# A change to a kernel

A Trainium2 kernel in Tile. Each change is traced through the code before it is run; then its result is given, and at the end why.

## The inputs

The reference program's inputs, by name, type and shape:

~~~text
x: float32 [64, 32, 256]
ctx_512: float32 [64, 257, 128]
L0_xattn_Wq: float32 [256, 1024]
L0_xattn_Wk: float32 [128, 1024]
L0_xattn_Wv: float32 [128, 1024]
L0_xattn_Wo: float32 [1024, 256]
L0_xattn_bo: float32 [256]
L0_attn_Wq: float32 [256, 256]
L0_attn_bq: float32 [256]
L0_attn_Wk: float32 [256, 256]
L0_attn_bk: float32 [256]
L0_attn_Wv: float32 [256, 256]
L0_attn_bv: float32 [256]
L0_attn_Wo: float32 [256, 256]
L0_attn_bo: float32 [256]
L0_attn_nrope_freq: float32 [1]
L0_ffn_Wr: float32 [8, 256]
L0_ffn_br: float32 [8]
L0_ffn_Wl1: float32 [8, 256, 1024]
L0_ffn_bl1: float32 [8, 1024]
L0_ffn_Wl2: float32 [8, 512, 256]
L0_ffn_bl2: float32 [8, 256]
L0_ffn_biases_N: float32 [8]
~~~

## The kernel

This version passes the check below.

~~~python
import math
from contextlib import ExitStack
import concourse.bass as bass
import concourse.tile as tile
from concourse import mybir
from concourse.masks import make_identity
from concourse._compat import with_exitstack
FP = mybir.dt.float32
U32 = mybir.dt.uint32
AF = mybir.ActivationFunctionType
ALU = mybir.AluOpType
AX = mybir.AxisListType
PSUM = bass.MemoryType.PSUM
P = 128
D = 256
TOK = 2048
NT = TOK // P
SEQ = 32
NB = 64
KVD = 128
M = 257
MC = 2
ML = MC * P
XH = 16
HD = 64
AH = 4
NE = 8
HID = 512
CAP = TOK
RW = D + NE + 1
NBK = (2 * TOK) // P + NE - 1
W1LEN = 2 * 2 * HID + 8
W2LEN = 4 * D
WBUF = 3
EPS = 1e-5
BASE = 10000.0
MIN_L = 1.0 - 17 / 100.0
SDT_L = (BASE - MIN_L * BASE) * 2.0
ANGLE = 2.0 * math.pi / (SEQ - 1)
QK_SCALE = HD**-0.5
@with_exitstack
def block_kernel(
    ctx: ExitStack,
    tc: tile.TileContext,
    x: bass.AP,
    ctx_t: bass.AP,
    ctx_a: bass.AP,
    ctx_last: bass.AP,
    xwq_t: bass.AP,
    xwk_t: bass.AP,
    xwv_t: bass.AP,
    xwo: bass.AP,
    xbo: bass.AP,
    awqkv: bass.AP,
    abqkv: bass.AP,
    awo: bass.AP,
    abo: bass.AP,
    freq: bass.AP,
    wr_t: bass.AP,
    br: bass.AP,
    bias_n: bass.AP,
    wall1: bass.AP,
    wall2: bass.AP,
    b2: bass.AP,
    out: bass.AP,
):
    nc = tc.nc
    SP = mybir.EngineType.SP
    ctx.enter_context(tc.manual_schedule(engines={SP}))
    const = ctx.enter_context(tc.tile_pool(name="const", bufs=1))
    ps = ctx.enter_context(tc.tile_pool(name="ps", bufs=3, space=PSUM))
    copies = [0]
    def evacuate(dst, src):
        copies[0] += 1
        if copies[0] % 2:
            nc.vector.tensor_copy(dst, src)
        else:
            nc.scalar.copy(dst, src)
    ident = const.tile([P, P], FP, name="ident")
    make_identity(nc, ident)
    minus_half = const.tile([P, 1], FP, name="minus_half")
    nc.gpsimd.memset(minus_half, -0.5)
    zero = const.tile([P, 1], FP, name="zero")
    nc.gpsimd.memset(zero, 0.0)
    half_pi = const.tile([P, 1], FP, name="half_pi")
    nc.gpsimd.memset(half_pi, math.pi / 2)
    expert_id = const.tile([P, NE], FP, name="expert_id")
    nc.gpsimd.iota(
        expert_id, [[1, NE]], base=0, channel_multiplier=0, allow_small_or_imprecise_dtypes=True
    )
    def load(dst, src):
        nc.sync.dma_start(out=dst, in_=src)
    xs = [const.tile([P, D], FP, name=f"x{t}") for t in range(NT)]
    xbo_bc = const.tile([P, D], FP, name="xbo_bc")
    w_qk = const.tile([P, XH, 2, KVD], FP, name="w_qk")
    w_vo = const.tile([P, XH, D], FP, name="w_vo")
    attn = ExitStack()
    kvp = attn.enter_context(tc.tile_pool(name="kv", bufs=2))
    def load_context(t):
        kvT = kvp.tile([P, 4, M], FP, tag="kvT", name=f"kvT{t}")
        kvA = kvp.tile([P, 4, MC, KVD], FP, tag="kvA", name=f"kvA{t}")
        load(kvT, ctx_t[:, 4 * t : 4 * t + 4, :])
        load(kvA, ctx_a[:, 4 * t : 4 * t + 4, :, :])
        return kvT, kvA
    setup = ExitStack()
    raw = setup.enter_context(tc.tile_pool(name="raw", bufs=1))
    xwq_sb = raw.tile([P, XH // 2, D], FP, name="xwq_sb")
    xwk_sb = raw.tile([P, XH // 2, KVD], FP, name="xwk_sb")
    xwv_sb = raw.tile([P, XH // 2, KVD], FP, name="xwv_sb")
    xwo_sb = raw.tile([P, XH // 2, D], FP, name="xwo_sb")
    load(xwq_sb, xwq_t.rearrange("(c p) k -> p c k", p=P))
    load(xwk_sb, xwk_t.rearrange("(c p) k -> p c k", p=P))
    for t in range(2):
        load(xs[t], x[t * P : (t + 1) * P, :])
    load(xwv_sb, xwv_t.rearrange("(c p) k -> p c k", p=P))
    load(xwo_sb, xwo.rearrange("(c p) k -> p c k", p=P))
    context0 = load_context(0)
    last_sb = const.tile([P, NB], FP, name="last_sb")
    load(last_sb, ctx_last)
    load(xbo_bc, xbo.partition_broadcast(P))
    for h in range(XH):
        c, r = h // 2, (h % 2) * HD
        pq = ps.tile([P, 2, KVD], FP, tag="s", name=f"pq{h}")
        for k in range(2):
            nc.tensor.matmul(
                pq[:, k, :],
                xwq_sb[r : r + HD, c, k * P : (k + 1) * P],
                xwk_sb[r : r + HD, c, :],
                start=True,
                stop=True,
            )
        if h % 2:
            nc.vector.tensor_scalar_mul(w_qk[:, h, :, :], pq, QK_SCALE)
        else:
            nc.scalar.mul(w_qk[:, h, :, :], pq, QK_SCALE)
    for h in range(XH):
        c, r = h // 2, (h % 2) * HD
        pv = ps.tile([P, D], FP, tag="t", name=f"pv{h}")
        nc.tensor.matmul(
            pv, xwv_sb[r : r + HD, c, :], xwo_sb[r : r + HD, c, :], start=True, stop=True
        )
        evacuate(w_vo[:, h, :], pv)
    u_last = tc.dram_tile([4, NB * 4, D], FP, name="u_last")
    u_sb = raw.tile([P, XH // 2, D], FP, name="u_sb")
    for c in range(XH // 2):
        pu = ps.tile([P, D], FP, tag="t", name=f"pu{c}")
        for r in range(2):
            nc.tensor.matmul(
                pu[r * NB : (r + 1) * NB, :], last_sb, w_vo[:, 2 * c + r, :],
                start=True, stop=True,
            )
        evacuate(u_sb[:, c, :], pu)
    for h4 in range(4):
        r = h4 % 2 * NB
        load(
            u_last[h4].rearrange("(s g) d -> s g d", g=4),
            u_sb[r : r + NB, :, :].rearrange("p (g i) d -> p g i d", i=2)[:, :, h4 // 2, :],
        )
    setup.close()
    awqkv_sb = const.tile([P, 2, 3 * D], FP, name="awqkv_sb")
    awo_sb = const.tile([P, 2, D], FP, name="awo_sb")
    abqkv_bc = const.tile([P, 3 * D], FP, name="abqkv_bc")
    abo_bc = const.tile([P, D], FP, name="abo_bc")
    wr_sb = const.tile([P, 2, NE], FP, name="wr_sb")
    br_bc = const.tile([P, NE], FP, name="br_bc")
    bn_bc = const.tile([P, NE], FP, name="bn_bc")
    b2_sb = const.tile([NE, D], FP, name="b2_sb")
    base = const.tile([P, 1], FP, name="base")
    load(base, freq.partition_broadcast(P))
    load(awqkv_sb, awqkv.rearrange("(c p) k -> p c k", p=P))
    load(abqkv_bc, abqkv.partition_broadcast(P))
    load(awo_sb, awo.rearrange("(c p) k -> p c k", p=P))
    load(abo_bc, abo.partition_broadcast(P))
    load(wr_sb, wr_t.rearrange("(c p) k -> p c k", p=P))
    load(br_bc, br.partition_broadcast(P))
    load(bn_bc, bias_n.partition_broadcast(P))
    load(b2_sb, b2)
    cos = const.tile([P, 1, 16], FP, name="cos")
    sin = const.tile([P, 1, 16], FP, name="sin")
    with tc.tile_pool(name="rope", bufs=1) as rp:
        pos = rp.tile([P, 1], FP, name="pos")
        for s in range(P // SEQ):
            nc.gpsimd.iota(
                pos[s * SEQ : (s + 1) * SEQ, :],
                [[0, 1]],
                base=0,
                channel_multiplier=1,
                allow_small_or_imprecise_dtypes=True,
            )
        expo = rp.tile([P, 16], FP, name="expo")
        nc.gpsimd.iota(
            expo, [[-1, 16]], base=0, channel_multiplier=0, allow_small_or_imprecise_dtypes=True
        )
        expo16 = rp.tile([P, 16], FP, name="expo16")
        nc.vector.tensor_scalar(expo16, expo, 1.0 / 16.0, None, ALU.mult)
        sig = rp.tile([P, 1], FP, name="sig")
        nc.scalar.activation(sig, base, AF.Sigmoid, bias=zero)
        base2 = rp.tile([P, 1], FP, name="base2")
        nc.vector.tensor_scalar(base2, sig, SDT_L, MIN_L * BASE, ALU.mult, ALU.add)
        base16 = rp.tile([P, 16], FP, name="base16")
        nc.vector.tensor_copy(base16, base2.to_broadcast([P, 16]))
        inv_freq = rp.tile([P, 16], FP, name="inv_freq")
        nc.gpsimd.tensor_tensor(inv_freq, base16, expo16, ALU.pow)
        ang = rp.tile([P, 16], FP, name="ang")
        nc.vector.tensor_scalar(ang, inv_freq, pos, ANGLE, ALU.mult, ALU.mult)
        s4 = rp.tile([P, 16], FP, name="s4")
        c4 = rp.tile([P, 16], FP, name="c4")
        nc.scalar.activation(s4, ang, AF.Sin, bias=zero, scale=0.25)
        nc.scalar.activation(c4, ang, AF.Sin, bias=half_pi, scale=-0.25)
        s2 = rp.tile([P, 16], FP, name="s2")
        c2 = rp.tile([P, 16], FP, name="c2")
        nc.vector.scalar_tensor_tensor(s2, s4, 2.0, c4, ALU.mult, ALU.mult)
        nc.vector.tensor_mul(c2, s4, s4)
        nc.vector.tensor_scalar(c2, c2, -2.0, 1.0, ALU.mult, ALU.add)
        nc.vector.scalar_tensor_tensor(sin[:, 0, :], s2, 2.0, c2, ALU.mult, ALU.mult)
        nc.vector.tensor_mul(s4, s2, s2)
        nc.vector.tensor_scalar(cos[:, 0, :], s4, -2.0, 1.0, ALU.mult, ALU.add)
    routed = tc.dram_tile([NE * CAP, RW], FP, name="routed")
    diag = [const.tile([P, AH, P], FP, name=f"diag{i}") for i in range(2)]
    for d in diag:
        nc.gpsimd.memset(d, 0.0)
    u_ring = [const.tile([P, D], FP, name=f"u{i}") for i in range(3)]
    p_last = [
        [const.tile([P, 32], FP, name=f"p_last{i}_{b}") for b in range(4)] for i in range(2)
    ]
    for u in u_ring:
        nc.gpsimd.memset(u, 0.0)
    for ring in p_last:
        for p in ring:
            nc.gpsimd.memset(p, 0.0)
    def iota(shape, pattern, base, by_partition, name):
        it = const.tile([P] + shape, FP, name=name)
        nc.gpsimd.iota(
            it,
            pattern,
            base=base,
            channel_multiplier=by_partition,
            allow_small_or_imprecise_dtypes=True,
        )
        return it
    ones = const.tile([P, P], FP, name="ones")
    nc.gpsimd.memset(ones, 1.0)
    before = iota([P], [[1, P]], 0, -1, "before")
    nc.vector.tensor_scalar(before, before, 0.0, None, ALU.is_gt)
    region = iota([1, NE], [[0, 1], [CAP, NE]], 0, 0, "region")
    expert_id2 = iota([2, NE], [[0, 2], [1, NE]], 0, 0, "expert_id2")
    upto = iota([NE, NE], [[1, NE], [-1, NE]], 0, 0, "upto")
    nc.vector.tensor_scalar(upto, upto, 0.0, None, ALU.is_ge)
    blk = iota([NBK, NE], [[1, NBK], [0, NE]], 0, 0, "blk")
    blk_expert = iota([NBK, NE], [[0, NBK], [1, NE]], 0, 0, "blk_expert")
    blk1 = iota([NBK, 1], [[1, NBK], [0, 1]], 0, 0, "blk1")
    row = iota([1], [[0, 1]], 0, 1, "row")
    minus_spare = iota([1], [[0, 1]], -TOK, -1, "minus_spare")
    token = iota([NT], [[P, NT]], 0, 1, "token")
    seen = const.tile([P, NE], FP, name="seen")
    nc.gpsimd.memset(seen, 0.0)
    none = const.tile([P, 1, RW], FP, name="none")
    nc.gpsimd.memset(none, 0.0)
    load(out[TOK : TOK + P, :], none[:, 0, :D])
    with attn:
        qp = attn.enter_context(tc.tile_pool(name="q", bufs=3))
        pp = attn.enter_context(tc.tile_pool(name="p", bufs=3))
        ptp = attn.enter_context(tc.tile_pool(name="pt", bufs=2))
        wk = attn.enter_context(tc.tile_pool(name="wk", bufs=2))
        sm = attn.enter_context(tc.tile_pool(name="sm", bufs=4))
        def normed(t, name, xn=None):
            st = sm.tile([P, 6], FP, tag="st", name=f"st{name}{t}")
            mv = sm.tile([P, 2], FP, tag="mv", name=f"mv{name}{t}")
            nc.vector.bn_stats(st, xs[t])
            nc.vector.bn_aggr(mv, st)
            ve = sm.tile([P, 1], FP, tag="ve", name=f"ve{name}{t}")
            nc.vector.tensor_scalar(ve, mv[:, 1:2], EPS, None, ALU.add)
            rstd = sm.tile([P, 1], FP, tag="rstd", name=f"rstd{name}{t}")
            nc.gpsimd.tensor_tensor(rstd, ve, minus_half, ALU.pow)
            if xn is None:
                xn = wk.tile([P, D], FP, tag="xn", name=f"xn{name}{t}")
            nc.vector.tensor_scalar(xn, xs[t], mv[:, 0:1], rstd, ALU.subtract, ALU.mult)
            return xn
        def transposed(dst, src, n, name):
            pt = ps.tile([P, n, P], FP, tag="t", name=f"tr{name}")
            for k in range(n):
                nc.tensor.transpose(pt[:, k, :], src[:, k * P : (k + 1) * P], ident)
            evacuate(dst, pt)
        def load_last(t):
            for h4 in range(4):
                load(
                    u_ring[t % 3][h4 * 32 : h4 * 32 + 16, :],
                    u_last[h4, 16 * t : 16 * t + 16, :],
                )
        queries = {}
        def cross_queries(c):
            xqT = wk.tile([P, 2, 2 * P], FP, tag="xqT", name=f"xqT{c}")
            for j in range(2):
                t = 2 * c + j
                xn = normed(t, "q")
                transposed(xqT[:, :, j * P : (j + 1) * P], xn, 2, f"q{t}")
            qs = [qp.tile([P, 4, XH, SEQ], FP, tag="q", name=f"q{2 * c + j}") for j in range(2)]
            for j in range(2):
                queries[2 * c + j] = qs[j]
            yield
            for h in range(XH):
                pq = ps.tile([P, 2 * P], FP, tag="a", bufs=2, name=f"pq{c}_{h}")
                for k in range(2):
                    nc.tensor.matmul(
                        pq, w_qk[:, h, k, :], xqT[:, k, :], start=(k == 0), stop=(k == 1)
                    )
                for j in range(2):
                    evacuate(
                        qs[j][:, :, h, :],
                        pq[:, j * P : (j + 1) * P].rearrange("p (b n) -> p b n", n=SEQ),
                    )
                if h % 2:
                    yield
        def cross_probs(t, b, kvT):
            qb = queries[t][:, b, :, :].rearrange("p h n -> p (h n)")
            sums = sm.tile([P, 4], FP, tag="sums", name=f"sums{t}_{b}")
            pr = pp.tile([P, 4, M], FP, tag="pr", name=f"pr{t}_{b}")
            for g in range(4):
                s = ps.tile([P, M], FP, tag="s", name=f"s{t}_{b}_{g}")
                nc.tensor.matmul(
                    s, qb[:, g * P : (g + 1) * P], kvT[:, b, :], start=True, stop=True
                )
                nmx = sm.tile([P, 1], FP, tag="nmx", name=f"nmx{t}_{b}_{g}")
                nc.vector.tensor_reduce(nmx, s, AX.X, ALU.max, negate=True)
                nc.scalar.activation(
                    pr[:, g, :], s, AF.Exp, bias=nmx, accum_out=sums[:, g : g + 1]
                )
            inv = sm.tile([P, 4], FP, tag="inv", name=f"inv{t}_{b}")
            nc.vector.reciprocal(inv, sums)
            for g in range(4):
                nc.vector.tensor_scalar(
                    pr[:, g, :ML], pr[:, g, :ML], inv[:, g : g + 1], None, ALU.mult
                )
            last = p_last[t % 2][b]
            nc.vector.tensor_tensor(last[:, 4 * b : 4 * b + 4], pr[:, :, ML], inv, ALU.mult)
            return pr
        def probs_transposed(t, b, pr, lastT):
            pts = []
            for j in range(MC):
                tp = ps.tile([P, 4 * P], FP, tag="t", name=f"tp{t}_{b}_{j}")
                for g in range(4):
                    nc.tensor.transpose(
                        tp[:, g * P : (g + 1) * P], pr[:, g, j * P : (j + 1) * P], ident
                    )
                pt = ptp.tile([P, 4 * P], FP, tag=f"pt{j}", name=f"pt{t}_{b}_{j}")
                if j == 0:
                    nc.vector.tensor_copy(pt, tp)
                else:
                    nc.scalar.copy(pt, tp)
                pts.append(pt)
            nc.vector.transpose(lastT[:, b, :], p_last[t % 2][b])
            return pts
        def cross_mix(t, b, pts, kvA, cT):
            pa = ps.tile([P, 4 * P], FP, tag="a", bufs=2, name=f"pa{t}_{b}")
            for j in range(MC):
                nc.tensor.matmul(
                    pa, kvA[:, b, j, :], pts[j], start=(j == 0), stop=(j == MC - 1)
                )
            nc.vector.tensor_copy(cT[:, :, b, :], pa.rearrange("p (h n) -> p h n", n=SEQ))
        def cross_output(t, cT, lastT, ut):
            xb = wk.tile([P, D], FP, tag="xb", name=f"xb{t}")
            nc.gpsimd.tensor_tensor(xb, xs[t], xbo_bc, ALU.add)
            po = ps.tile([P, D], FP, tag="a", bufs=2, name=f"po{t}")
            for h in range(XH):
                nc.tensor.matmul(
                    po,
                    cT[:, h, :, :].rearrange("p b n -> p (b n)"),
                    w_vo[:, h, :],
                    start=(h == 0),
                    stop=False,
                )
            nc.tensor.matmul(
                po, lastT.rearrange("p b n -> p (b n)"), ut, start=False, stop=True
            )
            nc.vector.tensor_tensor(xs[t], po, xb, ALU.add)
        def self_attention(t):
            xn = normed(t, "s")
            xaT = wk.tile([P, 2, P], FP, tag="xaT", name=f"xaT{t}")
            transposed(xaT, xn, 2, f"s{t}")
            yield
            qkv = wk.tile([P, 3 * D], FP, tag="qkv", name=f"qkv{t}")
            for lo, hi in ((0, 512), (512, 768)):
                pq = ps.tile([P, hi - lo], FP, tag="a", bufs=2, name=f"pqkv{t}_{lo}")
                for k in range(2):
                    nc.tensor.matmul(
                        pq, xaT[:, k, :], awqkv_sb[:, k, lo:hi], start=(k == 0), stop=(k == 1)
                    )
                nc.vector.tensor_tensor(qkv[:, lo:hi], pq, abqkv_bc[:, lo:hi], ALU.add)
            heads = qkv[:, : 2 * D].rearrange("p (h d) -> p h d", d=HD)
            x1, x2 = heads[:, :, 32:48], heads[:, :, 48:64]
            cb, sb = cos.to_broadcast([P, 2 * AH, 16]), sin.to_broadcast([P, 2 * AH, 16])
            x1s = wk.tile([P, 2 * AH, 16], FP, tag="x1s", name=f"x1s{t}")
            x2s = wk.tile([P, 2 * AH, 16], FP, tag="x2s", name=f"x2s{t}")
            nc.vector.tensor_tensor(x1s, x1, sb, ALU.mult)
            nc.vector.tensor_tensor(x2s, x2, sb, ALU.mult)
            nc.vector.tensor_tensor(x1, x1, cb, ALU.mult)
            nc.vector.tensor_tensor(x2, x2, cb, ALU.mult)
            nc.vector.tensor_tensor(x1, x1, x2s, ALU.subtract)
            nc.vector.tensor_tensor(x2, x2, x1s, ALU.add)
            yield
            qkT = wk.tile([P, 4, P], FP, tag="qkT", name=f"qkT{t}")
            transposed(qkT, qkv, 4, f"qk{t}")
            yield
            sc = wk.tile([P, 2, 2, SEQ], FP, tag="sc", name=f"sc{t}")
            mx = sm.tile([P, 2, 2, 1], FP, tag="amx", name=f"amx{t}")
            for par in range(2):
                pss = ps.tile([P, 2, SEQ], FP, tag="s", name=f"pss{t}_{par}")
                r = par * HD
                for hh in range(2):
                    for b in range(4):
                        nc.tensor.matmul(
                            pss[b * SEQ : (b + 1) * SEQ, hh, :],
                            qkT[r : r + HD, hh, b * SEQ : (b + 1) * SEQ],
                            qkT[r : r + HD, 2 + hh, b * SEQ : (b + 1) * SEQ],
                            start=True,
                            stop=True,
                        )
                nc.vector.tensor_reduce(mx[:, par, :, :], pss, AX.X, ALU.max)
                nc.vector.tensor_tensor(
                    sc[:, par, :, :],
                    pss,
                    mx[:, par, :, :].to_broadcast([P, 2, SEQ]),
                    ALU.subtract,
                )
            scf = sc.rearrange("p a h s -> p (a h) s")
            pr = wk.tile([P, AH, SEQ], FP, tag="apr", name=f"apr{t}")
            nc.scalar.activation(pr, scf, AF.Exp, bias=zero, scale=QK_SCALE)
            sums = sm.tile([P, AH, 1], FP, tag="asums", name=f"asums{t}")
            nc.vector.tensor_reduce(sums, pr, AX.X, ALU.add)
            inv = sm.tile([P, AH, 1], FP, tag="ainv", name=f"ainv{t}")
            nc.vector.reciprocal(inv, sums)
            nc.vector.tensor_tensor(pr, pr, inv.to_broadcast([P, AH, SEQ]), ALU.mult)
            dg = diag[t % 2]
            for b in range(4):
                r = slice(b * SEQ, (b + 1) * SEQ)
                nc.vector.transpose(dg[r, :, r], pr[r, :, :])
            yield
            pot = ps.tile([P, 2, P], FP, tag="a", bufs=2, name=f"pot{t}")
            for h in range(AH):
                par, hh = h % 2, h // 2
                nc.tensor.matmul(
                    pot[par * HD : (par + 1) * HD, hh, :],
                    qkv[:, 2 * D + h * HD : 2 * D + (h + 1) * HD],
                    dg[:, par * 2 + hh, :],
                    start=True,
                    stop=True,
                )
            oT = wk.tile([P, 2, P], FP, tag="oT", name=f"oT{t}")
            evacuate(oT, pot)
            yield
            xb = wk.tile([P, D], FP, tag="xb", name=f"axb{t}")
            nc.gpsimd.tensor_tensor(xb, xs[t], abo_bc, ALU.add)
            po = ps.tile([P, D], FP, tag="a", bufs=2, name=f"apo{t}")
            for k in range(2):
                nc.tensor.matmul(po, oT[:, k, :], awo_sb[:, k, :], start=(k == 0), stop=(k == 1))
            nc.vector.tensor_tensor(xs[t], po, xb, ALU.add)
        def route(t):
            xr = wk.tile([P, RW], FP, tag="xr", name=f"xr{t}")
            normed(t, "r", xr[:, 0:D])
            nc.gpsimd.tensor_copy(xr[:, RW - 1 : RW], token[:, t : t + 1])
            xT = wk.tile([P, 2, P], FP, tag="xrT", name=f"xrT{t}")
            transposed(xT, xr, 2, f"r{t}")
            yield
            pr = ps.tile([P, NE], FP, tag="s", name=f"pr{t}")
            for k in range(2):
                nc.tensor.matmul(pr, xT[:, k, :], wr_sb[:, k, :], start=(k == 0), stop=(k == 1))
            sc = sm.tile([P, NE], FP, tag="rsc", name=f"rsc{t}")
            nc.vector.tensor_tensor(sc, pr, br_bc, ALU.add)
            sel = sm.tile([P, NE], FP, tag="rsel", name=f"rsel{t}")
            nc.vector.tensor_tensor(sel, sc, bn_bc, ALU.add)
            top = sm.tile([P, 8], FP, tag="rtop", name=f"rtop{t}")
            nc.vector.max(top, sel)
            idx = sm.tile([P, 8], U32, tag="ridx", name=f"ridx{t}")
            nc.vector.max_index(idx, top, sel)
            idf = sm.tile([P, 2, 1], FP, tag="ridf", name=f"ridf{t}")
            nc.vector.tensor_copy(idf[:, :, 0], idx[:, 0:2])
            two = sm.tile([P, 2, NE], FP, tag="rtwo", name=f"rtwo{t}")
            nc.vector.tensor_tensor(
                two, expert_id2, idf.to_broadcast([P, 2, NE]), ALU.is_equal
            )
            both = sm.tile([P, NE], FP, tag="rboth", name=f"rboth{t}")
            nc.vector.tensor_tensor(both, two[:, 0, :], two[:, 1, :], ALU.add)
            nmx = sm.tile([P, 1], FP, tag="rnmx", name=f"rnmx{t}")
            nc.vector.tensor_reduce(nmx, sc, AX.X, ALU.max, negate=True)
            ex = sm.tile([P, NE], FP, tag="rex", name=f"rex{t}")
            nc.scalar.activation(ex, sc, AF.Exp, bias=nmx)
            nc.vector.tensor_tensor(ex, ex, both, ALU.mult)
            tot = sm.tile([P, 1], FP, tag="rtot", name=f"rtot{t}")
            nc.vector.tensor_reduce(tot, ex, AX.X, ALU.add)
            inv = sm.tile([P, 1], FP, tag="rinv", name=f"rinv{t}")
            nc.vector.reciprocal(inv, tot)
            ew = xr[:, D : D + NE]
            nc.vector.tensor_scalar(ew, ex, inv, None, ALU.mult)
            yield
            pk = ps.tile([P, NE], FP, tag="s", name=f"pk{t}")
            nc.tensor.matmul(pk, before, both, start=True, stop=False)
            nc.tensor.matmul(pk, ones, seen, start=False, stop=True)
            at = sm.tile([P, 1, NE], FP, tag="rat", name=f"rat{t}")
            nc.vector.tensor_tensor(at[:, 0, :], pk, region[:, 0, :], ALU.add)
            nc.vector.tensor_tensor(seen, seen, both, ALU.add)
            nc.vector.tensor_tensor(two, two, at.to_broadcast([P, 2, NE]), ALU.mult)
            slot = sm.tile([P, 2], FP, tag="rslot", name=f"rslot{t}")
            nc.vector.tensor_reduce(slot, two, AX.X, ALU.add)
            slots = sm.tile([P, 2], U32, tag="rslots", name=f"rslots{t}")
            nc.vector.tensor_copy(slots, slot)
            for k in range(2):
                nc.gpsimd.indirect_dma_start(
                    out=routed[:, :],
                    out_offset=bass.IndirectOffsetOnAxis(ap=slots[:, k : k + 1], axis=0),
                    in_=xr,
                    in_offset=None,
                )
            pw = ps.tile([NE, P], FP, tag="t", name=f"pw{t}")
            nc.tensor.transpose(pw, ew, ident)
            ewT = sm.tile([NE, P], FP, tag="rewT", bufs=2, name=f"rewT{t}")
            nc.vector.tensor_copy(ewT, pw)
            yield
            pb = ps.tile([P, D], FP, tag="a", bufs=2, name=f"pb{t}")
            nc.tensor.matmul(pb, ewT, b2_sb, start=True, stop=True)
            nc.vector.tensor_tensor(xs[t], pb, xs[t], ALU.add)
            nc.sync.dma_start(out=out[t * P : (t + 1) * P, :], in_=xs[t])
        def rest(t, cT, lastT, ut):
            cross_output(t, cT, lastT, ut)
            yield
            yield from self_attention(t)
            yield
            yield from route(t)
        kvs = {0: context0}
        for _ in cross_queries(0):
            pass
        seqs = [(t, b) for t in range(NT) for b in range(4)]
        probs = cross_probs(0, 0, kvs[0][0])
        behind, ahead = iter(()), iter(())
        for n, (t, b) in enumerate(seqs):
            if b == 0:
                cT = wk.tile([P, XH, 4, SEQ], FP, tag="cT", name=f"cT{t}")
                lastT = wk.tile([P, 4, SEQ], FP, tag="lastT", name=f"lastT{t}")
                if t + 1 < NT:
                    kvs[t + 1] = load_context(t + 1)
                if t % 2 == 0 and t + 2 < NT:
                    for j in (t + 2, t + 3):
                        load(xs[j], x[j * P : (j + 1) * P, :])
                if t % 2 == 1 and t + 1 < NT:
                    ahead = cross_queries((t + 1) // 2)
            if b == 2:
                load_last(t)
            if b == 3:
                for _ in ahead:
                    pass
            if n < NE:
                load(
                    routed[n * CAP : (n + 1) * CAP, :].rearrange("(p r) c -> p r c", p=P),
                    none.to_broadcast([P, CAP // P, RW]),
                )
            now = probs
            if n + 1 < len(seqs):
                t1, b1 = seqs[n + 1]
                probs = cross_probs(t1, b1, kvs[t1][0])
            next(behind, None)
            next(ahead, None)
            pts = probs_transposed(t, b, now, lastT)
            next(behind, None)
            next(ahead, None)
            cross_mix(t, b, pts, kvs[t][1], cT)
            next(behind, None)
            next(ahead, None)
            if b == 3:
                for _ in behind:
                    pass
                behind = rest(t, cT, lastT, u_ring[t % 3])
        for _ in behind:
            pass
    with ExitStack() as ffn:
        tb = ffn.enter_context(tc.tile_pool(name="tb", bufs=1))
        xp = ffn.enter_context(tc.tile_pool(name="xp", bufs=5))
        gp = ffn.enter_context(tc.tile_pool(name="gp", bufs=2))
        def small(shape, name, dt=FP):
            return tb.tile([P] + shape, dt, name=name)
        def over_blocks(op, a, b, name):
            by = small([NBK, NE], name + "_by")
            nc.vector.tensor_tensor(by, a, b, op)
            total = small([NBK, 1], name)
            nc.vector.tensor_reduce(total, by, AX.X, ALU.add)
            return by, total
        pc = ps.tile([P, NE], FP, tag="s", name="pc")
        nc.tensor.matmul(pc, ones, seen, start=True, stop=True)
        count = small([1, NE], "count")
        nc.vector.tensor_copy(count[:, 0, :], pc)
        rounded = small([NE], "rounded", U32)
        nc.vector.tensor_scalar(rounded, count[:, 0, :], float(P - 1), None, ALU.add)
        whole = small([NE], "whole", U32)
        nc.vector.tensor_scalar(whole, rounded, 7, None, ALU.logical_shift_right)
        nb = small([1, NE], "nb")
        nc.vector.tensor_copy(nb[:, 0, :], whole)
        nbs = small([NE, NE], "nbs")
        nc.vector.tensor_tensor(nbs, upto, nb.to_broadcast([P, NE, NE]), ALU.mult)
        last = small([1, NE], "last")
        nc.vector.tensor_reduce(last[:, 0, :], nbs, AX.X, ALU.add)
        wide = [P, NBK, NE]
        past, eb = over_blocks(ALU.is_ge, blk, last.to_broadcast(wide), "eb")
        _, begin = over_blocks(ALU.mult, past, nb.to_broadcast(wide), "begin")
        mine = small([NBK, NE], "mine")
        nc.vector.tensor_tensor(mine, blk_expert, eb.to_broadcast(wide), ALU.is_equal)
        _, many = over_blocks(ALU.mult, mine, count.to_broadcast(wide), "many")
        ebf, beginf, manyf, blkf = (a[:, :, 0] for a in (eb, begin, many, blk1))
        place = small([NBK], "place")
        nc.vector.tensor_tensor(place, blkf, beginf, ALU.subtract)
        nc.vector.tensor_scalar(place, place, float(P), row, ALU.mult, ALU.add)
        valid = small([NBK], "valid")
        nc.vector.tensor_tensor(valid, place, manyf, ALU.is_lt)
        spare = small([NBK], "spare")
        nc.vector.tensor_scalar(spare, valid, 1.0, minus_spare, ALU.subtract, ALU.mult)
        meta = small([3, NBK], "meta", U32)
        top = small([NBK], "top")
        nc.vector.tensor_tensor(top, blkf, beginf, ALU.subtract)
        nc.vector.tensor_scalar(top, top, float(P), None, ALU.mult)
        nc.vector.scalar_tensor_tensor(top, ebf, float(CAP), top, ALU.mult, ALU.add)
        nc.vector.tensor_scalar(meta[:, 0, :], top, float(NE * CAP - P), None, ALU.min)
        nc.vector.tensor_scalar(meta[:, 1, :], ebf, float(NE - 1), None, ALU.min)
        other = small([NBK], "other")
        nc.vector.tensor_tensor(other[:, WBUF:], ebf[:, WBUF:], ebf[:, :-WBUF], ALU.not_equal)
        nc.gpsimd.memset(other[:, :WBUF], 1.0)
        nc.vector.scalar_tensor_tensor(
            meta[:, 2, :], ebf, float(NE), other, ALU.is_lt, ALU.mult
        )
        w1buf = [tb.tile([P, W1LEN], FP, name=f"w1buf{i}") for i in range(WBUF)]
        w2buf = [tb.tile([P, W2LEN], FP, name=f"w2buf{i}") for i in range(WBUF)]
        def number(k, b, most):
            return nc.values_load(
                meta[0:1, k, b : b + 1],
                engines=[SP],
                min_val=0,
                max_val=most,
                skip_runtime_bounds_check_because="formed from counts that bound it",
            )
        def weights(dst, src, b, e, fresh):
            nc.sync.dma_start(
                out=dst[b % WBUF],
                in_=src[bass.ds(e * P, P), :],
                cond=fresh > 0,
            )
        def gathered(b):
            xg = xp.tile([P, RW], FP, tag="xg", name=f"xg{b}")
            nc.sync.dma_start(
                out=xg, in_=routed[bass.ds(number(0, b, NE * CAP - P), P), :]
            )
            return xg
        def prepared(b, xg):
            pt = ps.tile([P, 2, P], FP, tag="a", bufs=2, name=f"pxT{b}")
            for k in range(2):
                nc.tensor.transpose(pt[:, k, :], xg[:, k * P : (k + 1) * P], ident)
            xT = xp.tile([P, 2, P], FP, tag="bxT", name=f"bxT{b}")
            nc.scalar.copy(xT, pt)
            gates = xp.tile([P, NE], FP, tag="gates", name=f"gates{b}")
            nc.vector.tensor_tensor(gates, xg[:, D : D + NE], mine[:, b, :], ALU.mult)
            gate = xp.tile([P, 1], FP, tag="gate", name=f"gate{b}")
            nc.vector.tensor_reduce(gate, gates, AX.X, ALU.add)
            to = xp.tile([P, 1], U32, tag="to", name=f"to{b}")
            nc.vector.tensor_tensor(to, xg[:, RW - 1 : RW], spare[:, b : b + 1], ALU.add)
            return xT, gate, to
        B1 = 4 * HID
        def hidden(b, xT):
            w = w1buf[b % WBUF]
            pa = ps.tile([P, 4, P], FP, tag="s", name=f"pa{b}")
            pb = ps.tile([P, 4, P], FP, tag="t", name=f"pb{b}")
            for half, dst in enumerate((pa, pb)):
                for j in range(4):
                    for k in range(2):
                        lo = k * 2 * HID + (half * 4 + j) * P
                        nc.tensor.matmul(
                            dst[:, j, :], w[:, lo : lo + P], xT[:, k, :],
                            start=(k == 0), stop=(k == 1),
                        )
            sa = gp.tile([P, 4, P], FP, tag="sa", name=f"sa{b}")
            g = gp.tile([P, 4, P], FP, tag="g", name=f"g{b}")
            for j in range(4):
                nc.scalar.activation(
                    sa[:, j, :], pa[:, j, :], AF.Silu, bias=w[:, B1 + j : B1 + j + 1]
                )
            for j in range(4):
                nc.vector.scalar_tensor_tensor(
                    g[:, j, :], pb[:, j, :], w[:, B1 + 4 + j : B1 + 5 + j], sa[:, j, :],
                    ALU.add, ALU.mult,
                )
            return g
        def combined(b, g, gate, to):
            w = w2buf[b % WBUF]
            py = ps.tile([P, D], FP, tag="a", bufs=2, name=f"py{b}")
            for j in range(4):
                nc.tensor.matmul(
                    py, g[:, j, :], w[:, j * D : (j + 1) * D],
                    start=(j == 0), stop=(j == 3),
                )
            y = gp.tile([P, D], FP, tag="y", name=f"y{b}")
            nc.vector.tensor_scalar(y, py, gate, None, ALU.mult)
            nc.gpsimd.indirect_dma_start(
                out=out[:, :],
                out_offset=bass.IndirectOffsetOnAxis(ap=to[:, 0:1], axis=0),
                in_=y,
                in_offset=None,
                compute_op=ALU.add,
            )
        ready, gs, xgs, experts = {}, {}, {}, {}
        with tc.manual_schedule(engines={mybir.EngineType.PE}):
            for b in range(-2, NBK + 3):
                if b + 2 < NBK:
                    xgs[b + 2] = gathered(b + 2)
                if 0 <= b < NBK:
                    experts[b] = number(1, b, NE - 1), number(2, b, 1)
                    weights(w1buf, wall1, b, *experts[b])
                if 0 <= b - 1 < NBK:
                    ready[b - 1] = prepared(b - 1, xgs.pop(b - 1))
                if 0 <= b - 2 < NBK:
                    gs[b - 2] = hidden(b - 2, ready[b - 2][0])
                if 0 <= b - 3 < NBK:
                    _, gate, to = ready.pop(b - 3)
                    combined(b - 3, gs.pop(b - 3), gate, to)
                if 0 <= b < NBK:
                    weights(w2buf, wall2, b, *experts.pop(b))
def kernel(**inputs):
    import numpy as np
    import concourse.bacc as bacc
    from concourse.bass_utils import run_bass_kernel_spmd
    a = {k: np.asarray(v) for k, v in inputs.items()}
    ctx512 = a["ctx_512"]
    def by_row(name, n):
        w = a[f"L0_ffn_{name}"].reshape(NE, n, P, -1)
        return w.transpose(0, 2, 1, 3).reshape(NE * P, -1)
    laid = {
        "x": a["x"].reshape(TOK, D),
        "ctx_t": ctx512.transpose(2, 0, 1),
        "ctx_a": ctx512[:, :ML].reshape(NB, MC, P, KVD).transpose(2, 0, 1, 3),
        "ctx_last": ctx512[:, ML].T,
        "xwq_t": a["L0_xattn_Wq"].T,
        "xwk_t": a["L0_xattn_Wk"].T,
        "xwv_t": a["L0_xattn_Wv"].T,
        "xwo": a["L0_xattn_Wo"],
        "xbo": a["L0_xattn_bo"],
        "awqkv": np.concatenate([a[f"L0_attn_W{n}"] for n in "qkv"], axis=1),
        "abqkv": np.concatenate([a[f"L0_attn_b{n}"] for n in "qkv"]),
        "awo": a["L0_attn_Wo"],
        "abo": a["L0_attn_bo"],
        "freq": a["L0_attn_nrope_freq"],
        "wr_t": a["L0_ffn_Wr"].T,
        "br": a["L0_ffn_br"],
        "bias_n": a["L0_ffn_biases_N"],
        "wall1": np.concatenate([by_row("Wl1", 2), by_row("bl1", 8)], axis=1),
        "wall2": by_row("Wl2", 4),
        "b2": a["L0_ffn_bl2"],
    }
    nc = bacc.Bacc("TRN2", target_bir_lowering=False, num_devices=1)
    arrays, args = {}, []
    for name, v in laid.items():
        v = np.ascontiguousarray(v)
        arrays[f"in_{name}"] = v
        args.append(
            nc.dram_tensor(
                f"in_{name}", v.shape, mybir.dt.from_np(v.dtype), kind="ExternalInput"
            ).ap()
        )
    args.append(nc.dram_tensor("out_x", (TOK + P, D), FP, kind="ExternalOutput").ap())
    with tile.TileContext(nc) as tc:
        block_kernel(tc, *args)
    r = run_bass_kernel_spmd(nc, [arrays], core_ids=[0])
    return r.results[0]["out_x"][:TOK].reshape(NB, SEQ, D)
~~~

## The check

Each version is built for the chip and then run in the instruction-level simulator with its race detector on. The run must end, and the outputs must be finite and agree with the reference within bounds. A version can fail by a data race, a semaphore race, a deadlock, NaN or inf, wrong values, a read of memory that it has not written, or a refusal by the build. The simulator fills memory that was never written with NaN and refuses most reads of bytes that still belong to an earlier tile. Tile gives a tile its slot at its first write; tiles of one tag take their slots in the order in which the code first writes them, while other ready work may be reordered; a deadlock over slots is found when the kernel is built.

## Change 1, to the kernel above

~~~diff
--- before.py
+++ after.py
@@ -256,6 +256,8 @@
     nc.gpsimd.memset(seen, 0.0)
     none = const.tile([P, 1, RW], FP, name="none")
     nc.gpsimd.memset(none, 0.0)
+    for e in range(NE):
+        load(routed[e * CAP : e * CAP + P, :], none[:, 0, :])
     load(out[TOK : TOK + P, :], none[:, 0, :D])
     with attn:
         qp = attn.enter_context(tc.tile_pool(name="q", bufs=3))
@@ -547,11 +549,6 @@
             if b == 3:
                 for _ in ahead:
                     pass
-            if n < NE:
-                load(
-                    routed[n * CAP : (n + 1) * CAP, :].rearrange("(p r) c -> p r c", p=P),
-                    none.to_broadcast([P, CAP // P, RW]),
-                )
             now = probs
             if n + 1 < len(seqs):
                 t1, b1 = seqs[n + 1]
@@ -603,20 +600,27 @@
         nc.vector.tensor_tensor(mine, blk_expert, eb.to_broadcast(wide), ALU.is_equal)
         _, many = over_blocks(ALU.mult, mine, count.to_broadcast(wide), "many")
         ebf, beginf, manyf, blkf = (a[:, :, 0] for a in (eb, begin, many, blk1))
+        first = small([NBK], "first")
+        nc.vector.tensor_tensor(first, blkf, beginf, ALU.subtract)
+        nc.vector.tensor_scalar(first, first, float(P), None, ALU.mult)
+        start = small([NBK], "start")
+        nc.vector.tensor_scalar(start, manyf, float(P), 0.0, ALU.subtract, ALU.max)
+        nc.vector.tensor_tensor(start, start, first, ALU.min)
         place = small([NBK], "place")
-        nc.vector.tensor_tensor(place, blkf, beginf, ALU.subtract)
-        nc.vector.tensor_scalar(place, place, float(P), row, ALU.mult, ALU.add)
+        nc.vector.tensor_scalar(place, start, row, None, ALU.add)
         valid = small([NBK], "valid")
         nc.vector.tensor_tensor(valid, place, manyf, ALU.is_lt)
+        nc.vector.tensor_tensor(first, place, first, ALU.is_ge)
+        nc.vector.tensor_tensor(valid, valid, first, ALU.mult)
         spare = small([NBK], "spare")
         nc.vector.tensor_scalar(spare, valid, 1.0, minus_spare, ALU.subtract, ALU.mult)
         meta = small([3, NBK], "meta", U32)
-        top = small([NBK], "top")
-        nc.vector.tensor_tensor(top, blkf, beginf, ALU.subtract)
-        nc.vector.tensor_scalar(top, top, float(P), None, ALU.mult)
-        nc.vector.scalar_tensor_tensor(top, ebf, float(CAP), top, ALU.mult, ALU.add)
-        nc.vector.tensor_scalar(meta[:, 0, :], top, float(NE * CAP - P), None, ALU.min)
-        nc.vector.tensor_scalar(meta[:, 1, :], ebf, float(NE - 1), None, ALU.min)
+        expert = small([NBK], "expert")
+        nc.vector.tensor_scalar(expert, ebf, float(NE - 1), None, ALU.min)
+        nc.vector.tensor_copy(meta[:, 1, :], expert)
+        nc.vector.scalar_tensor_tensor(
+            meta[:, 0, :], expert, float(CAP), start, ALU.mult, ALU.add
+        )
         other = small([NBK], "other")
         nc.vector.tensor_tensor(other[:, WBUF:], ebf[:, WBUF:], ebf[:, :-WBUF], ALU.not_equal)
         nc.gpsimd.memset(other[:, :WBUF], 1.0)
@@ -653,12 +657,15 @@
             nc.scalar.copy(xT, pt)
             gates = xp.tile([P, NE], FP, tag="gates", name=f"gates{b}")
             nc.vector.tensor_tensor(gates, xg[:, D : D + NE], mine[:, b, :], ALU.mult)
-            gate = xp.tile([P, 1], FP, tag="gate", name=f"gate{b}")
-            nc.vector.tensor_reduce(gate, gates, AX.X, ALU.add)
-            to = xp.tile([P, 1], U32, tag="to", name=f"to{b}")
-            nc.vector.tensor_tensor(to, xg[:, RW - 1 : RW], spare[:, b : b + 1], ALU.add)
-            return xT, gate, to
+            nc.vector.tensor_reduce(gate[:, b : b + 1], gates, AX.X, ALU.add)
+            nc.vector.scalar_tensor_tensor(
+                to[:, b : b + 1], xg[:, RW - 1 : RW], valid[:, b : b + 1], spare[:, b : b + 1],
+                ALU.mult, ALU.add,
+            )
+            return xT
         B1 = 4 * HID
+        gate = small([NBK], "gate")
+        to = small([NBK], "to", U32)
         def hidden(b, xT):
             w = w1buf[b % WBUF]
             pa = ps.tile([P, 4, P], FP, tag="s", name=f"pa{b}")
@@ -683,7 +690,7 @@
                     ALU.add, ALU.mult,
                 )
             return g
-        def combined(b, g, gate, to):
+        def combined(b, g):
             w = w2buf[b % WBUF]
             py = ps.tile([P, D], FP, tag="a", bufs=2, name=f"py{b}")
             for j in range(4):
@@ -691,11 +698,11 @@
                     py, g[:, j, :], w[:, j * D : (j + 1) * D],
                     start=(j == 0), stop=(j == 3),
                 )
-            y = gp.tile([P, D], FP, tag="y", name=f"y{b}")
-            nc.vector.tensor_scalar(y, py, gate, None, ALU.mult)
+            y = gp.tile([P, D], FP, tag="y", bufs=4, name=f"y{b}")
+            nc.vector.tensor_scalar(y, py, gate[:, b : b + 1], None, ALU.mult)
             nc.gpsimd.indirect_dma_start(
                 out=out[:, :],
-                out_offset=bass.IndirectOffsetOnAxis(ap=to[:, 0:1], axis=0),
+                out_offset=bass.IndirectOffsetOnAxis(ap=to[:, b : b + 1], axis=0),
                 in_=y,
                 in_offset=None,
                 compute_op=ALU.add,
@@ -711,10 +718,9 @@
                 if 0 <= b - 1 < NBK:
                     ready[b - 1] = prepared(b - 1, xgs.pop(b - 1))
                 if 0 <= b - 2 < NBK:
-                    gs[b - 2] = hidden(b - 2, ready[b - 2][0])
+                    gs[b - 2] = hidden(b - 2, ready.pop(b - 2))
                 if 0 <= b - 3 < NBK:
-                    _, gate, to = ready.pop(b - 3)
-                    combined(b - 3, gs.pop(b - 3), gate, to)
+                    combined(b - 3, gs.pop(b - 3))
                 if 0 <= b < NBK:
                     weights(w2buf, wall2, b, *experts.pop(b))
 def kernel(**inputs):
~~~

### Trace

1. The hunks, in order.
- Hunk 1: eight loads zero only rows `e*CAP .. e*CAP+127` of DRAM `routed`, from `none[:, 0, :]`, shape [128, 265].
- Hunk 2: removes the loads that zeroed all 2048 rows of each expert region.
- Hunk 3: new `tb` tiles `first`, `start`, `expert`, each [128, 39]; `place`, `valid`, `meta[:, 0, :]`, `meta[:, 1, :]` are formed anew; `top` goes.
- Hunk 4: `gate` and `to` become single [128, 39] `tb` tiles written one column per block; `to` becomes token × valid + spare.
- Hunks 5 and 6: `combined` reads column `b` of `gate` and `to`; tag `y` gets 4 slots.
- Hunk 7: `ready` holds only `xT`, popped at `hidden`.

2. Which rows of `routed` are now written? `slot` is `pk + region`, where `pk` counts earlier tokens for that expert, so expert e with count c gets rows e·2048 .. e·2048+c−1 from the scatters. With hunk 1 the written set per expert is rows 0 .. max(c,128)−1. Everything above is NaN. The counts sum to 4096 and each is at most 2048. NBK = 32 + 8 − 1 = 39.

3. Order of zeroing and scatter. The removed loads wrote `routed` before the scatter of `route(0)` in program order; the new loads also come before it. Both are DMAs on the tile `routed`, a `tc.dram_tile`, and the scatter names `out=routed[:, :]`, which overlaps the zeroed rows, so the write-after-write wait carries over. The eight loads touch disjoint rows. `none` is set by the `memset` on the line above them.

4. Real blocks: does a gather stay inside written rows? `first = (blk − begin)·128`, `start = min(max(many − 128, 0), first)`, gather offset `expert·2048 + start`, 128 rows.
- c = 500, nb = (500+127)>>7 = 4. Block 0: first 0, start min(372,0) = 0, rows 0..127. Block 2: first 256, start 256, rows 256..383. Block 3: first 384, start 372, rows 372..499. All are below 500.
- c = 512: last block first 384, start 384, rows 384..511.
- c = 50: nb 1, start max(−78,0) = 0, rows 0..127; rows 50..127 hold the zeros of hunk 1.
- c = 0: nb 0, no block is assigned to it.
In general start + 127 ≤ max(c−128,0) + 127 = max(c,128) − 1, the written set of step 2. The `ALU.max` and `ALU.min` lines close it.

5. Idle blocks. Sum of nb lies between 32 and 39. For a block at or past the total, `past` is all ones, eb = 8, `mine` is all zero, many = 0, begin = total. first ≥ 0, so start = min(0, first) = 0; expert = min(8,7) = 7; offset 14336, rows 14336..14463, written by the e = 7 load of hunk 1 or by scatters. For real blocks first is also non-negative, since begin sums nb over the experts already past. The largest offset is 7·2048 + 1920 = 16256, equal to `NE * CAP - P` in `number(0, b, ...)`. The values are whole numbers under 2^24, exact in fp32.

6. Does the slid last block count a token twice? `valid = (place < many) · (place ≥ first)`. For c = 500, block 3: place = 372..499, valid for 384..499 only; rows 372..383 belong to block 2, where place 256..383 is all valid. Each token row is valid in exactly one block. `tensor_tensor(first, place, first, ALU.is_ge)` overwrites `first` element for element; its earlier reader, the `min` into `start`, precedes it and is a tracked dependency. The last reader, the multiply into `valid`, wants the mask. `meta[:, 0, :]` uses `start`, which is not overwritten.

7. Where do invalid rows land? spare = (valid − 1)·minus_spare, with minus_spare = −2048 − p: 0 when valid, 2048 + p otherwise. An invalid row may now carry a real token number, for instance 700. The old sum would give 2748 + p, beyond the 2176 rows of `out`. The new line computes `xg[:, RW-1:RW] · valid + spare`, giving 0 + 2048 + p, range 2048..2175. The token value is finite by step 4, so the product with 0 is 0. The Trainium skill, DMA: Bandwidth & Descriptors, states that scatter indices must be unique within one DMA: valid rows of one expert hold distinct tokens below 2048, spare rows differ by p.

8. Can spare rows turn NaN? They start as zeros from `load(out[TOK : TOK + P, :], ...)`. Duplicated rows now add real finite outputs there, and the host drops them by `[:TOK]`. Idle blocks have gate 0 through `mine`, and finite `xg`. Their weight loads are skipped, but buffers 0..2 were loaded at blocks 0..2, where `other` is 1 and eb < 8 because the total is at least 32. So y is 0 × finite.

9. Operands. The new `scalar_tensor_tensor` has two [128,1] SBUF tensors and a pointer scalar, all fp32 from partition 0, with a U32 output; the Trainium skill, VectorE: DVE Perf Modes, restricts differing start partitions, and these agree. `place` uses `row` as one pointer scalar. Column slices start at byte 4b, aligned for 4-byte types. `to[:, b:b+1]` as an index operand is one U32 per partition at a column offset, the form of `slots[:, k:k+1]`. `gate` and `to` are assigned after `prepared` is defined but before the loop calls it, so the closure resolves.

10. Shared `gate` and `to`. Trip b = 1 writes column 0; trip 3 writes column 2, then `combined(0)` reads column 0. Trip 39 writes column 38, trip 41 reads it. Every column is written two trips before its read and never rewritten. If Tile tracked the whole tile, the write of column 3 in trip 4 would wait for scatter 0. That scatter needs `y0`, whose VectorE instruction is earlier in program order, so no cycle forms.

11. Slots. `y` with 4 slots lets `y4` wait on scatter 0 instead of `y2`. The scatters still accumulate into `out[:, :]` as tracked writes of one tensor; the Trainium skill's DMA page warns that accumulating DMAs to the same bytes need a completion wait, and that dependency comes from the destination, not the slot count. Two slots already allowed two scatters in flight otherwise. `bxT` is written in trip b+1 and read in trip b+2, two live of five. Growth is 2 KiB for `y` and under 1 KiB for small tiles, in a phase after the attention pools are released.

12. Weighing. No fault was followed to a failure. The riskiest new access is the gather `routed[bass.ds(number(0, ...), P), :]` over a region no longer zeroed in full; `start = min(max(many − 128, 0), first)` with the hunk 1 loads keeps it on written rows. How the simulator checks a dynamically offset read of a partly written DRAM tile is not printed, and the Trainium skill does not say; that is the residual risk. The version is expected to pass.

Verdict before the run: it passes the check (chance of passing: 85 in 100).

### Result

The version passed the check. It also gave the right result on a Trainium2 chip.

## Why change 1 passed

A near version produced NaN or inf:

~~~text
NonfiniteError: routed_326 has 5830 nan elements, 17.1875%
~~~

From that version to this one (the hunks that bear on the fault; 3 others are left out):

~~~diff
--- before.py
+++ after.py
@@ -257,4 +257,6 @@
     none = const.tile([P, 1, RW], FP, name="none")
     nc.gpsimd.memset(none, 0.0)
+    for e in range(NE):
+        load(routed[e * CAP : e * CAP + P, :], none[:, 0, :])
     load(out[TOK : TOK + P, :], none[:, 0, :D])
     with attn:
@@ -599,18 +601,25 @@
         _, many = over_blocks(ALU.mult, mine, count.to_broadcast(wide), "many")
         ebf, beginf, manyf, blkf = (a[:, :, 0] for a in (eb, begin, many, blk1))
+        first = small([NBK], "first")
+        nc.vector.tensor_tensor(first, blkf, beginf, ALU.subtract)
+        nc.vector.tensor_scalar(first, first, float(P), None, ALU.mult)
+        start = small([NBK], "start")
+        nc.vector.tensor_scalar(start, manyf, float(P), 0.0, ALU.subtract, ALU.max)
+        nc.vector.tensor_tensor(start, start, first, ALU.min)
         place = small([NBK], "place")
-        nc.vector.tensor_tensor(place, blkf, beginf, ALU.subtract)
-        nc.vector.tensor_scalar(place, place, float(P), row, ALU.mult, ALU.add)
+        nc.vector.tensor_scalar(place, start, row, None, ALU.add)
         valid = small([NBK], "valid")
         nc.vector.tensor_tensor(valid, place, manyf, ALU.is_lt)
+        nc.vector.tensor_tensor(first, place, first, ALU.is_ge)
+        nc.vector.tensor_tensor(valid, valid, first, ALU.mult)
         spare = small([NBK], "spare")
         nc.vector.tensor_scalar(spare, valid, 1.0, minus_spare, ALU.subtract, ALU.mult)
         meta = small([3, NBK], "meta", U32)
-        top = small([NBK], "top")
-        nc.vector.tensor_tensor(top, blkf, beginf, ALU.subtract)
-        nc.vector.tensor_scalar(top, top, float(P), None, ALU.mult)
-        nc.vector.scalar_tensor_tensor(top, ebf, float(CAP), top, ALU.mult, ALU.add)
-        nc.vector.tensor_scalar(meta[:, 0, :], top, float(NE * CAP - P), None, ALU.min)
-        nc.vector.tensor_scalar(meta[:, 1, :], ebf, float(NE - 1), None, ALU.min)
+        expert = small([NBK], "expert")
+        nc.vector.tensor_scalar(expert, ebf, float(NE - 1), None, ALU.min)
+        nc.vector.tensor_copy(meta[:, 1, :], expert)
+        nc.vector.scalar_tensor_tensor(
+            meta[:, 0, :], expert, float(CAP), start, ALU.mult, ALU.add
+        )
         other = small([NBK], "other")
         nc.vector.tensor_tensor(other[:, WBUF:], ebf[:, WBUF:], ebf[:, :-WBUF], ALU.not_equal)
@@ -649,10 +658,13 @@
             gates = xp.tile([P, NE], FP, tag="gates", name=f"gates{b}")
             nc.vector.tensor_tensor(gates, xg[:, D : D + NE], mine[:, b, :], ALU.mult)
-            gate = xp.tile([P, 1], FP, tag="gate", name=f"gate{b}")
-            nc.vector.tensor_reduce(gate, gates, AX.X, ALU.add)
-            to = xp.tile([P, 1], U32, tag="to", name=f"to{b}")
-            nc.vector.tensor_tensor(to, xg[:, RW - 1 : RW], spare[:, b : b + 1], ALU.add)
-            return xT, gate, to
+            nc.vector.tensor_reduce(gate[:, b : b + 1], gates, AX.X, ALU.add)
+            nc.vector.scalar_tensor_tensor(
+                to[:, b : b + 1], xg[:, RW - 1 : RW], valid[:, b : b + 1], spare[:, b : b + 1],
+                ALU.mult, ALU.add,
+            )
+            return xT
         B1 = 4 * HID
+        gate = small([NBK], "gate")
+        to = small([NBK], "to", U32)
         def hidden(b, xT):
             w = w1buf[b % WBUF]
~~~

The risk was the gather in `gathered`: 128 rows of `routed`, which is no longer zeroed in full. The rule comes from the check's text and the code: unwritten memory is NaN, so every gathered row needs a writer.

The near version drops the zeroing but keeps `top`, (block − begin)·128 plus the expert's base, so a last block runs past the expert's count. A gather holds 128 × 265 = 33920 elements; 5830 of them is 17.1875%, exactly 22 rows. The failing read is likely a last block with 106 tokens and 22 unwritten rows; the message names no instruction or expert. In the first kernel the same `top` lines were protected by the loads that zeroed all 2048 rows of each region.

Here `start` is `many − 128`, floored at 0 by `ALU.max` and capped at `first` by `ALU.min`, so a block ends at row max(count, 128) − 1 or lower. `load(routed[e * CAP : e * CAP + P, :], none[:, 0, :])` covers counts under 128 and idle blocks, which read rows 14336..14463. Rows repeated by the slide are masked by `place` `is_ge` `first`, and multiplying the token by `valid[:, b : b + 1]` sends them to rows 2048..2175 of `out`. Versions with only some of these lines: not run.

The trace in hindsight. Step 4 decided it: "start + 127 ≤ max(c−128,0) + 127" matches the written set of step 2, with steps 5 to 7 closing idle blocks, repeated rows and the spare index. Steps 3 and 11 rested on Tile's dependency tracking of DRAM tensors, whose code is not printed; the pass with the race detector on bears them out for this run. The doubt of step 12 is settled: `routed` keeps unwritten rows and passes, and the near version's 17.1875% is a share of 128 rows, so the check falls on the rows read and not on the whole tile.

To carry over. When a change drops the full zeroing of a DRAM buffer that is scattered into by count and gathered in fixed 128-row blocks, bound the last row of each gather for a partial last block, a count under 128 and an idle block. If the last block is slid back onto written rows, check that the repeated rows are masked and their scatter index stays in range.
